# A change to a kernel

A Trainium2 kernel in raw Bass. Each change is traced through the code before it is run; then its result is given, and at the end why.

## The inputs

The reference program's inputs, by name, type and shape:

~~~text
x: float32 [32, 64, 128]
ctx_1024: float32 [32, 1601, 128]
L0_xattn_qkv_w: float32 [384, 128]
L0_xattn_qkv_b: float32 [384]
L0_xattn_sa_out_w: float32 [128, 128]
L0_xattn_sa_out_b: float32 [128]
L0_xattn_in_proj_w: float32 [384, 128]
L0_xattn_in_proj_b: float32 [384]
L0_xattn_mha_out_w: float32 [128, 128]
L0_xattn_mha_out_b: float32 [128]
L0_xattn_lin1_w: float32 [512, 128]
L0_xattn_lin1_b: float32 [512]
L0_xattn_lin2_w: float32 [128, 512]
L0_xattn_lin2_b: float32 [128]
L0_xattn_ln1_g: float32 [128]
L0_xattn_ln1_b: float32 [128]
L0_xattn_ln2_g: float32 [128]
L0_xattn_ln2_b: float32 [128]
L0_xattn_ln3_g: float32 [128]
L0_xattn_ln3_b: float32 [128]
L0_attn_wq: float32 [128, 128]
L0_attn_w_down: float32 [128, 64]
L0_attn_wk_up: float32 [64, 128]
L0_attn_wv_up: float32 [64, 128]
L0_attn_wo: float32 [128, 128]
L0_ffn_gate_weight: float32 [32, 128]
L0_ffn_e_score_correction_bias: float32 [32]
L0_ffn_experts_gate_up: float32 [32, 128, 128]
L0_ffn_experts_down: float32 [32, 128, 64]
L0_ffn_shared_gate_w: float32 [128, 128]
L0_ffn_shared_up_w: float32 [128, 128]
L0_ffn_shared_down_w: float32 [128, 128]
L1_xattn_W_Q: float32 [128, 128]
L1_xattn_b_Q: float32 [128]
L1_xattn_W_K: float32 [128, 128]
L1_xattn_b_K: float32 [128]
L1_xattn_W_V: float32 [128, 128]
L1_xattn_b_V: float32 [128]
L1_xattn_W_O: float32 [128, 128]
L1_xattn_b_O: float32 [128]
L1_attn_Wq: float32 [128, 128]
L1_attn_bq: float32 [128]
L1_attn_Wk: float32 [128, 128]
L1_attn_bk: float32 [128]
L1_attn_Wv: float32 [128, 128]
L1_attn_bv: float32 [128]
L1_attn_Wo: float32 [128, 128]
L1_attn_bo: float32 [128]
L1_attn_Ws1: float32 [128, 64]
L1_attn_bs1: float32 [64]
L1_attn_Ws2: float32 [64, 1]
L1_attn_bs2: float32 [1]
L1_ffn_W_in: float32 [2040, 128]
L1_ffn_b_in: float32 [2040]
L1_ffn_W_out: float32 [128, 2040]
~~~

## The kernel

This version passes the check below. Parts that the changes do not touch are left out, as marked.

~~~python
from contextlib import ExitStack
import numpy as np
import concourse.bass as bass
from concourse import mybir
ALU = mybir.AluOpType
ACT = mybir.ActivationFunctionType
AX = mybir.AxisListType
F32 = mybir.dt.float32
BF16 = mybir.dt.bfloat16
B, S, D, NK = 32, 64, 128, 1601
N = B * S
CH = 512
NC = N // CH
EPS = 1e-5
MASKED = -1e30
E, EI, TOPK, NG, TOPG = 32, 64, 6, 8, 4
GS = E // NG
ROUTE_SCALE = 2.5
TREES, NODES, INNER, LEAVES = 8, 255, 127, 128
FF = 512
SEL_K = 16
RAW = 96
ROWS = 98
TILE = 128
KTILES = [(t * TILE, min(TILE, NK - t * TILE)) for t in range(-(-NK // TILE))]
BIG = 3e38
SLOTS = 4
class Attention:
# ... lines 29 to 75 left out
    def merged(self, main, prep, keys):
        K, V, M, R = ([j for j in self.jobs if j[0] == k] for k in "KVMR")
# ... lines 78 to 80 left out
        n = self.NE
        parts = [[] for _ in range(n)]
        first, steps = FIRST, n - 1 - FIRST
        for i, v in enumerate(V):
            parts[i // 2 if self.H == 16 else i].append(v)
        for i, m in enumerate(M):
            parts[first + i * steps // len(M)].append(m)
        parts[n - 1].append(("Z", 0))
        out = [("S", 0)] if main else []
        for e in range(n):
# ... lines 91 to 94 left out
            if prep:
                out += parts[e]
            if keys and e == n - KSTEP:
                out += K
# ... lines 99 to 105 left out
FIRST, KSTEP = 2, 3
WORK = 3
def bank_plan(att):
    order = [s for s in att.merged(False, True, True) if s[0] in "KVMR"]
    count = [0] * WORK
    plan = {}
    for u in range(2):
        for j, job in enumerate(order):
            bank = (u * len(order) + j) % WORK
            plan[(u, job)] = (bank, count[bank], j)
            count[bank] += 1
    lead = [0] * WORK
    first = []
    for j in range(att.nk):
        bank = plan[(1, ("K", j))][0]
        first.append((bank, lead[bank]))
        lead[bank] += 1
    return plan, count, len(order), lead, first
XA0 = Attention("xa0", 8, True)
SA0 = Attention("sa0", 16, False, masked=True, values_k=64)
XA1 = Attention("xa1", 16, True)
SA1 = Attention("sa1", 16, False, masked=True)
W_PARTS = [("mean", 1), ("centre", D), ("ones", D), ("c_q", D), ("c_k", D), ("c_v", D), ("c_o", D), ("c_wq", D), ("bias", 64),
# ... lines 129 to 140 left out
W_COLS = _o
W_EARLY = W_AT["xa0_v"][0]
B_PARTS = [("ident16", D), ("tree", INNER + LEAVES + 1), ("hm2", 2), ("hm4", 4), ("krow", S), ("qrow", S)]
# ... lines 144 to 147 left out
B_COLS = _o
BIASES = ["c_bq", "c_bk", "c_bv", "c_bo", "g1", "b1", "bq0", "bk0", "bo0", "g2", "b2", "l1b0", "l1b1", "l1b2", "l1b3",
          "l2b", "g3", "b3", "bq1", "bk1", "bo1", "s_bq", "s_bk", "s_bo", "bs1", "bs2", "thr0", "thr1"]
BIAS_AT = {n: i for i, n in enumerate(BIASES)}
assert len(BIASES) <= 64
def kernel_body(nc, xT, ctxT, wpack, bpack, experts, picks, trees, outT):
    ctx = ExitStack()
    with ctx:
        def sb(name, shape, dt):
            return ctx.enter_context(nc.sbuf_tensor(name, shape, dt))
        sems = {}
        def sem(name):
            if name not in sems:
                sems[name] = ctx.enter_context(nc.semaphore(name))
            return sems[name]
        ps = ctx.enter_context(nc.psum_tensor("ps", [128, 8, 512], F32))
        W = sb("W", [128, W_COLS], F32)
        WB = sb("WB", [128, B_COLS], BF16)
        X = sb("X", [128, N], F32)
        T = sb("T", [128, N], F32)
        ABO = sb("ABO", [128, 10240], F32)
        A = ABO[:, 0:N]
        Bt = ABO[:, N:2 * N]
        C = sb("C", [128, N], F32)
        QS = sb("QS", [128, 4, N], BF16)
        HL = sb("HL", [128, 2, N], BF16)
        HLQ = ABO[:, 2 * N:3 * N].bitcast(BF16).rearrange("p (a n) -> p a n", a=2)
        CT = sb("CT", [128, 2, NK], F32)
        KST = sb("KST", [128, 2, 4, NK], BF16)
        KSA = KST[:, :, :, :].rearrange("p a g k -> p (a g k)")[:, 0:4 * N].rearrange("p (g n) -> p g n", g=4)
        KSS = sb("KSS", [128, 2, 4, S], BF16)
        V = sb("V", [128, 2, len(KTILES), 144], F32)
        QW = sb("QW", [128, 2, 16 * S], BF16)
        QSL = sb("QSL", [128, 2, 4, S], BF16)
        Pb = sb("Pb", [128, 2, 1024], F32)
        OE = sb("OE", [128, 2, 320], F32)
        MX = sb("MX", [128, 2, 32], F32)
        MG = sb("MG", [128, 2, 8], F32)
        MH = sb("MH", [128, 2, 8, 2], BF16)
        epst = sb("epst", [128, 1], F32)
        WARM = sb("WARM", [128, 1], F32)
        DEV = sb("DEV", [128, 16], F32)
        COL = sb("COL", [128, 16], F32)
        DEC = sb("DEC", [128, 2, CH], BF16)
        NSB = sb("NSB", [B, 2, S], BF16)
        def w(name, a=0, b=None, rows=128):
            o, n = W_AT[name]
            return W[0:rows, o + a:o + (n if b is None else b)]
        def wb(name, rows=128):
            o, n = B_AT[name]
            return WB[0:rows, o:o + n]
        def bias(name, rows=128):
            o = W_AT["bias"][0] + BIAS_AT[name]
            return W[0:rows, o:o + 1]
        def ck(t, c):
            return t[:, c * CH:(c + 1) * CH]
        def hi_bank(c):
            return ps[:, 4 + c, :]
        def lo_bank(c):
            return ps[:, c, :]
        def spread(role, eng, call, c, ready):
            diag_s, spread_s = sem("diag"), sem("spread")
            n = NC * call + c
            if role == "dve":
                eng.wait_ge(*ready)
                nc.vector.tensor_tensor(ck(C, c).rearrange("p (t q) -> p t q", t=4),
                                        w("ident").unsqueeze(1).broadcast_to([128, 4, 128]),
                                        COL[:, 4 * c:4 * c + 4].unsqueeze(2).broadcast_to([128, 4, 128]), ALU.mult
                                        ).then_inc(diag_s, 1)
            if role == "pe":
                eng.wait_ge(diag_s, n + 1)
                nc.tensor.matmul(hi_bank(c), w("ones"), ck(C, c), start=True, stop=True).then_inc(spread_s, 1)
            return spread_s, NC * call + 1
        def layernorm(role, eng, call, src, dst, ready, gain=None, shift=None):
            mean_s, xc_s, sq_s, var_s, sd_s, rc_s, scaled_s, out_s = (
                sem(f"ln_{k}") for k in ("mean", "centred", "square", "var", "dev", "recip", "scaled", "out"))
            n = call * NC
            rows = call + (call > 0)
            if role == "pe":
                for c in range(NC):
                    if ready is not None:
                        eng.wait_ge(ready[0], ready[1] + c)
                    nc.tensor.matmul(lo_bank(c), w("centre"), ck(src, c), start=True, stop=True).then_inc(mean_s, 1)
                for c in range(NC):
                    eng.wait_ge(sq_s, n + c + 1)
                    for i in range(4):
                        t = 4 * c + i
                        mm = nc.tensor.matmul(hi_bank(c // 2 * 2)[:, t % 8:t % 8 + 1], C[:, t * 128:(t + 1) * 128],
                                              w("mean", 0, 1), start=True, stop=True)
                    if c % 2:
                        mm.then_inc(var_s, 1)
            if role == "dve":
                for c in range(NC):
                    eng.wait_ge(mean_s, n + c + 1)
                    nc.vector.tensor_copy(ck(dst, c), lo_bank(c)).then_inc(xc_s, 1)
            if role == "act":
                nc.scalar.activation(WARM[:, :], epst[:, :], ACT.Sqrt)
                for c in range(NC):
                    eng.wait_ge(xc_s, n + c + 1)
                    nc.scalar.activation(ck(C, c), ck(dst, c), ACT.Square).then_inc(sq_s, 1)
            for h in range(2):
                if role == "act":
                    eng.wait_ge(var_s, 2 * call + h + 1)
                    nc.scalar.activation(DEV[:, 8 * h:8 * h + 8], hi_bank(2 * h)[:, 0:8], ACT.Sqrt, bias=epst[:, 0:1]
                                         ).then_inc(sd_s, 1)
                if role == "dve":
                    eng.wait_ge(sd_s, 2 * call + h + 1)
                    nc.vector.reciprocal(COL[:, 8 * h:8 * h + 8], DEV[:, 8 * h:8 * h + 8]).then_inc(rc_s, 1)
            for c in range(NC):
                spread_s, first = spread(role, eng, rows, c, (rc_s, 2 * call + c // 2 + 1))
            for c in range(NC):
                if role == "dve":
                    eng.wait_ge(xc_s, n + c + 1)
                    eng.wait_ge(spread_s, first + c)
                    if gain is None:
                        nc.vector.tensor_tensor(ck(dst, c), ck(dst, c), hi_bank(c), ALU.mult).then_inc(out_s, 1)
                    else:
                        nc.vector.scalar_tensor_tensor(ck(dst, c), ck(dst, c), bias(gain), hi_bank(c),
                                                       ALU.mult, ALU.mult).then_inc(scaled_s, 1)
                if role == "act" and gain is not None:
                    eng.wait_ge(scaled_s, n - NC + c + 1)
                    nc.scalar.activation(ck(dst, c), ck(dst, c), ACT.Identity, bias=bias(shift)).then_inc(out_s, 1)
            return out_s, n + 1
        def split_rows(role, eng, call, done, stacked, kind):
            stacked_s = sem("stacked")
            if role == "sp":
                eng.wait_ge(done[0], done[1] + NC - 1)
                order, parts = ((0, 0, 1), HLQ) if kind == "q" else ((0, 1, 0), HL)
                for g in range(4):
                    for p, part in enumerate(order):
                        eng.dma_start(stacked[32 * p:32 * p + 32, g, :],
                                      parts[32 * g:32 * g + 32, part, :]).then_inc(stacked_s, 16)
            return stacked_s, (call + 1) * 12 * 16
        def project_split(role, eng, call, weights, bname, ready, parts):
            pe_s, hi_s, lo_s = sem("proj_sum"), sem("proj_hi"), sem("proj_lo")
            n = call * NC
            for c in range(NC):
                if role == "pe":
                    eng.wait_ge(ready[0], ready[1] + c)
                    nc.tensor.matmul(lo_bank(c), weights, ck(T, c), start=True, stop=True).then_inc(pe_s, 1)
                if role == "act":
                    eng.wait_ge(pe_s, n + c + 1)
                    nc.scalar.activation(ck(parts[:, 0, :], c), lo_bank(c), ACT.Identity,
                                         bias=bias(bname)).then_inc(hi_s, 1)
                if role == "dve":
                    eng.wait_ge(hi_s, n + c + 1)
                    nc.vector.scalar_tensor_tensor(ck(parts[:, 1, :], c), lo_bank(c), bias(bname), ck(parts[:, 0, :], c),
                                                   ALU.add, ALU.subtract).then_inc(lo_s, 1)
            return lo_s, n + 1
        def load_context(role, eng, att, item):
            if role == "sp":
                eng.dma_start(CT[:, item, :], ctxT[item]).then_inc(sem(f"cross_ctx{item}"), 16)
        def attention(role, eng, att, part, inputs_ready, src=None, banks_ready=None):
            plan, per_pair, n_jobs, lead, first_keys = bank_plan(att)
            t = att.name
            kind = "cross" if att.cross else "self"
            W_, hg = att.W, att.hg
            Oall = (ABO[:, 6144:6144 + B * att.NO] if att.H == 8 else ABO[:, 0:B * att.NO]).rearrange(
                "p (b o) -> p b o", b=B)
            kst = KST if att.cross else KSS
            s_ctx = [sem(f"{kind}_ctx{i}") for i in range(2)]
            s_q = [sem(f"{kind}_q{i}") for i in range(2)]
            s_kst = [sem(f"{kind}_kst{i}") for i in range(2)]
            s_oout = [sem(f"{kind}_oout{i}") for i in range(2)]
            filled = sem(f"{kind}_filled")
            free = [sem(f"{kind}_free{i}") for i in range(WORK)]
            khi, mx, negm = sem(f"{kind}_khi"), sem(f"{kind}_mx"), sem(f"{kind}_negm")
            qbuilt, scores, exps, pv, oev = (sem(f"{kind}_{k}") for k in ("qbuilt", "scores", "exps", "pv", "oev"))
            ready = sem(f"{kind}_ready")
            kst_dmas = 12 if att.cross else 1
            rows = att.krows if att.masked else RAW
            counted = {}
            if att is SA1 or att is XA1:
                prev = XA0 if att.cross else SA0
                _, prev_pair, prev_jobs, _, _ = bank_plan(prev)
                for name, n in (("filled", prev_jobs), ("khi", prev.nk), ("mx", 2 if prev.cross else 1), ("negm", 1),
                                ("qbuilt", 1), ("scores", prev.NE), ("exps", prev.NE), ("pv", prev.NE), ("oev", 1)):
                    counted[f"{kind}_{name}"] = B * n
                for name, n in (("ctx", 1), ("q", 1), ("kst", kst_dmas), ("oout", 1)):
                    for i in range(2):
                        counted[f"{kind}_{name}{i}"] = B // 2 * 16 * n
                for i in range(WORK):
                    counted[f"{kind}_free{i}"] = B // 2 * prev_pair[i]
                counted[f"{kind}_ready"] = 1
            def base(s):
                return counted.get(s.name, 0)
            def settled(eng, role):
                eng.sem_inc(sem(f"{role}_settled"), 1)
            def half(b):
                if isinstance(b, int):
                    return b % 2, b // 2
                i, k = b
                return k % 2, i + k // 2
            def val(b):
                return b if isinstance(b, int) else b[0] * 2 + b[1]
            def cycle(b, job):
                if job[0] != "K":
                    return b
                return b - 1 if isinstance(b, int) else (b[0], b[1] - 1)
            def at_lead(b, job):
                return job[0] == "K" and isinstance(b, int) and b == 0
            def after_last_keys(b, job):
                return (att.cross and job[0] != "K" and isinstance(b, int) and b == B - 1
                        and plan[(0, job)][2] > plan[(0, ("K", 0))][2])
            def bank_of(b, job):
                if at_lead(b, job):
                    return first_keys[job[1]][0]
                return plan[(half(cycle(b, job))[0], job)][0]
            def filled_at(b, job):
                if at_lead(b, job):
                    return job[1] + 1
                c = cycle(b, job)
                keys = att.nk if after_last_keys(b, job) else 0
                return att.nk + val(c) * n_jobs + plan[(half(c)[0], job)][2] + 1 - keys
            def held_before(b, job):
                if at_lead(b, job):
                    return first_keys[job[1]][1]
                u, pair = half(cycle(b, job))
                bank, before, _ = plan[(u, job)]
                if after_last_keys(b, job):
                    before -= sum(plan[(u, ("K", j))][0] == bank for j in range(att.nk))
                return lead[bank] + pair * per_pair[bank] + before
            def freed_at(b, job):
                return held_before(b, job) + 1
            def is_first(b, n=1):
                return isinstance(b, int) and b < n
# ... lines 374 to 458 left out
            def act_step(main, prep, step):
# ... lines 460 to 478 left out
                if k == "K":
# ... lines 480 to 484 left out
                    eng.wait_ge(filled, base(filled) + filled_at(b, step))
                    nc.scalar.activation(HL[:, 0, c0:c0 + n], ps[:, 5 + bank_of(b, step), 0:n], ACT.Identity,
                                         bias=bias(f"bk{t[-1]}")).then_inc(khi, 1)
                if k == "R" and j == 0:
# ... lines 489 to 493 left out
            def dve_step(main, prep, step):
# ... lines 495 to 500 left out
                if k == "K":
                    c0, n = att.kchunks[j]
                    eng.wait_ge(khi, base(khi) + val(b) * len(att.kchunks) + j + 1)
                    nc.vector.scalar_tensor_tensor(HL[:, 1, c0:c0 + n], pb[:, 0:n], bias(f"bk{t[-1]}"),
                                                   HL[:, 0, c0:c0 + n], ALU.add, ALU.subtract).then_inc(free[bank], 1)
                if k == "V":
                    eng.wait_ge(filled, base(filled) + filled_at(b, step))
# ... lines 508 to 546 left out
            def pool_item(b):
                u, pair = half(b)
                eng.wait_ge(s_q[u], base(s_q[u]) + (pair + 1) * 16)
                if not is_first(b, 2):
                    eng.wait_ge(scores, base(scores) + (val(b) - 1) * att.NE)
                settled(eng, role)
                hm = wb("hm2" if hg == 2 else "hm4", rows=rows)
                out = QW[0:rows, u, 0:W_].rearrange("p (g h q) -> p g h q", g=4, h=hg)
                q4 = QSL[0:rows, u, :, :].unsqueeze(2).broadcast_to([rows, 4, hg, S])
                m4 = hm.unsqueeze(1).unsqueeze(3).broadcast_to([rows, 4, hg, S])
                nc.gpsimd.tensor_tensor(out, q4, m4, ALU.mult).then_inc(qbuilt, 1)
            def sp_context(b):
                u, pair = half(b)
                if not is_first(b, 2):
                    bb = b - 2 if isinstance(b, int) else (b[0] - 1, b[1])
                    last_v = ("V", len(att.vjobs) - 1)
                    eng.wait_ge(filled, base(filled) + filled_at(bb, last_v))
                    settled(eng, role)
                if not att.cross:
                    kk = att.values_k
                    eng.dma_start(CT[0:kk, u, 0:S], src[0:kk, bass.ds(val(b) * S, S)]).then_inc(s_ctx[u], 16)
                elif not is_first(b, 2):
                    eng.dma_start(CT[:, u, :], ctxT[val(b)]).then_inc(s_ctx[u], 16)
            def sp_queries(b):
                u, pair = half(b)
                if not is_first(b, 2):
                    eng.wait_ge(qbuilt, base(qbuilt) + val(b) - 1)
                    settled(eng, role)
                eng.dma_start(QSL[0:rows, u, :, :], QS[0:rows, :, bass.ds(val(b) * S, S)]).then_inc(s_q[u], 16)
            def sp_keys(b):
                u, pair = half(b)
                if not att.cross:
                    if not is_first(b, 2):
                        eng.wait_ge(scores, base(scores) + (val(b) - 1) * att.NE)
                        settled(eng, role)
                    eng.dma_start(KSS[0:rows, u, :, :], KSA[0:rows, :, bass.ds(val(b) * S, S)]).then_inc(s_kst[u], 16)
            def sp_stack(b):
                u, pair = half(b)
                if not is_first(b, 2):
                    eng.wait_ge(scores, base(scores) + (val(b) - 1) * att.NE)
                    settled(eng, role)
                for j in range(max(0, 4 - WORK), 4):
                    eng.wait_ge(free[bank_of(b, ("K", j))], base(free[bank_of(b, ("K", j))]) + freed_at(b, ("K", j)))
                    settled(eng, role)
                for p, part in enumerate((0, 1, 0)):
                    for g in range(4):
                        ins = eng.dma_start(KST[32 * p:32 * p + 32, u, g, :], HL[32 * g:32 * g + 32, part, 0:NK])
                        ins.then_inc(s_kst[u], 16)
            def sp_out(b):
                u, pair = half(b)
                eng.wait_ge(oev, base(oev) + val(b) + 1)
                settled(eng, role)
                eng.dma_start(Oall[:, val(b), :] if isinstance(b, int) else Oall[:, bass.ds(val(b), 1), :],
                              OE[:, u, 0:att.NO] if isinstance(b, int) else OE[:, u, 0:att.NO].unsqueeze(1)
                              ).then_inc(s_oout[u], 16)
            step_of = {"pe": pe_step, "act": act_step, "dve": dve_step}
            if part == "first" and att.cross:
                if role in step_of:
                    for j in range(att.nk):
                        step_of[role](None, 0, ("K", j))
                if role == "sp":
                    sp_stack(0)
                return None
            if part == "first":
                if role == "sp":
                    eng.wait_ge(*inputs_ready)
                    eng.wait_ge(sem("mask_rows"), 16 * (2 if att is SA0 else 2 + 8))
# ... lines 614 to 623 left out
            if role == "pe" and att is not SA1:
                eng.wait_ge(sem("ones_set"), 3)
            if role == "sp" or (role == "pool" and att.cross):
                eng.wait_ge(*inputs_ready)
            if role in step_of:
                f = step_of[role]
                def item(main, prep, keys):
                    for step in att.merged(main is not None, prep is not None, keys is not None):
                        f(main, keys if step[0] == "K" else prep, step)
# ... lines 633 to 640 left out
            if role == "pool":
# ... lines 642 to 644 left out
                with eng.Fori(1, B // 2) as i:
                    pool_item((i, 0))
                    pool_item((i, 1))
            if role == "sp":
                def sp_item(main, ahead):
                    if ahead is not None:
                        sp_context(ahead)
                        sp_queries(ahead)
                        if not is_first(ahead):
                            sp_stack(ahead)
                    if main is not None:
                        sp_out(main)
                def sp_self(main, ahead):
                    if ahead is not None:
                        sp_context(ahead)
                        sp_queries(ahead)
                    if main is not None:
                        sp_out(main)
                    if ahead is not None:
                        sp_keys(ahead)
# ... lines 665 to 688 left out
        def attention_out(role, eng, att, call, wname, den, bname, dst, residual):
# ... lines 690 to 695 left out
            nb = CH // S
            n = call * NC
            more = sum(att.blocks) - 2
            sel_before = NC * sum(sum(a.blocks) - 2 for a in (XA0, SA0, XA1)[:call])
            ms, quad = W_AT["m_sel"][0], W_AT["quad"][0]
            flat = CT[:, :, :].rearrange("p a n -> p (a n)")
            REC = flat[:, 0:CH]
            def own(c):
                return flat[:, (c + 1) * CH:(c + 2) * CH]
            def sel(r, c):
                return ck(C, c) if r == 0 else Pb[:, c // 2, c % 2 * CH:(c % 2 + 1) * CH]
            def bank(r, c):
                return lo_bank(c) if r == 0 else hi_bank(c)
            def block(r, h, c):
                return Oall[:, nb * c:nb * (c + 1), att.bases[r] + h * S:att.bases[r] + (h + 1) * S]
            def by_item(x):
                return x.rearrange("p (b q) -> p b q", b=nb)
            for c in range(NC):
                if role == "act":
                    if c == 0:
                        for s in s_oout:
# ... lines 717 to 741 left out
            if role == "dve":
                eng.wait_ge(den_s, n + NC)
                nc.vector.reciprocal(REC, ps[:, 4, :]).then_inc(rec_s, 1)
            if role == "act":
                eng.wait_ge(rec_s, call + 1)
                for c in range(NC):
                    nc.scalar.activation(own(c), REC, ACT.Copy, scale=W[:, quad + c:quad + c + 1]).then_inc(own_s, 1)
            def spread_heads(c):
                eng.wait_ge(own_s, n + c + 1)
                for r in range(2):
                    nc.tensor.matmul(bank(r, c), w(den, 64 + r * D, 64 + (r + 1) * D), own(c),
                                     start=True, stop=True).then_inc(spread_s, 1)
# ... lines 754 to 779 left out
        def diagonal_attention(role, eng, ready):
# ... lines 781 to 783 left out
            for c in range(NC):
                if role == "pe":
                    eng.wait_ge(ready[0], ready[1] + c)
                    nc.tensor.matmul(lo_bank(c), w("c_q"), ck(T, c), start=True, stop=True).then_inc(s["q"], 1)
                    nc.tensor.matmul(hi_bank(c), w("c_k"), ck(T, c), start=True, stop=True).then_inc(s["k"], 1)
                if role == "act":
                    eng.wait_ge(s["q"], c + 1)
                    nc.scalar.activation(ck(A, c), lo_bank(c), ACT.Identity, bias=bias("c_bq")).then_inc(s["qev"], 1)
# ... lines 792 to 796 left out
            for c in range(NC):
                if role == "pe":
# ... lines 799 to 804 left out
                    if c % 2:
                        mm.then_inc(s["s"], 1)
                if role == "act":
                    eng.wait_ge(s["v"], c + 1)
                    nc.scalar.activation(ck(Bt, c), lo_bank(c), ACT.Identity, bias=bias("c_bv")).then_inc(s["vev"], 1)
            for h in range(2):
                cols = slice(8 * h, 8 * h + 8)
                if role == "dve":
# ... lines 813 to 816 left out
                    nc.vector.scalar_tensor_tensor(COL[:, cols], hi_bank(2 * h)[:, 0:8], root, DEV[:, cols],
                                                   ALU.mult, ALU.subtract).then_inc(s["rel"], 1)
                if role == "act":
                    eng.wait_ge(s["rel"], h + 1)
                    nc.scalar.activation(COL[:, cols], COL[:, cols], ACT.Exp).then_inc(s["e"], 1)
# ... lines 822 to 844 left out
        def dense_ff(role, eng, ready):
            s = {k: sem(f"ff_{k}") for k in ("h", "relu", "y", "out")}
            nf = FF // D
            for f in range(nf + 1):
                for c in range(NC):
                    buf = Bt if f % 2 == 0 else C
                    if f < nf:
                        if role == "pe":
# ... lines 853 to 856 left out
                            nc.tensor.matmul(hi_bank(c), w("lin1", f * D, (f + 1) * D), ck(T, c),
                                             start=True, stop=True).then_inc(s["h"], 1)
                        if role == "act":
                            if f >= 2:
                                eng.wait_ge(s["y"], (f - 2) * NC + c + 1)
# ... lines 862 to 876 left out
        def add_to_stream(role, eng, ready):
            s = sem("l0_added")
            if role == "dve":
                for c in range(NC):
                    eng.wait_ge(ready[0], ready[1] + c)
                    nc.vector.tensor_tensor(ck(X, c), ck(X, c), ck(T, c), ALU.add).then_inc(s, 1)
            return s, 1
        def rotary(role, eng, call, wname, rows, srcT, ready, parts):
            s = {k: sem(f"rot_{k}") for k in ("pe", "cos", "sin", "rot", "hi", "lo")}
            n = call * NC
            o = W_AT["rope"][0]
            nb = CH // S
            for c in range(NC):
# ... lines 890 to 895 left out
                if role == "dve":
                    def tab(k):
                        return W[:, o + k * S:o + (k + 1) * S].unsqueeze(1).broadcast_to([128, nb, S])
                    eng.wait_ge(s["pe"], n + c + 1)
                    if call:
                        eng.wait_ge(s["lo"], c + 1)
                    nc.vector.tensor_tensor(ck(A, c).rearrange("p (b q) -> p b q", b=nb),
# ... lines 903 to 909 left out
                    nc.vector.tensor_tensor(ck(A, c), ck(A, c), ck(Bt, c), ALU.add).then_inc(s["rot"], 1)
                if role == "act":
                    eng.wait_ge(s["rot"], n + c + 1)
                    nc.scalar.activation(ck(parts[:, 0, :], c), ck(A, c), ACT.Copy).then_inc(s["hi"], 1)
                if role == "pool":
                    eng.wait_ge(s["hi"], n + c + 1)
                    nc.gpsimd.tensor_tensor(ck(parts[:, 1, :], c), ck(A, c), ck(parts[:, 0, :], c),
                                            ALU.subtract).then_inc(s["lo"], 1)
            return s["lo"], n + 1
        def moe_stage(role, eng, ready):
            s = {k: sem(f"moe_{k}") for k in ("logit", "score", "chain", "parts", "turned", "weights", "gu", "gate",
                                             "hid", "mid", "down", "out", "xhi", "xlo", "whi", "wlo")}
            NT = N // 128
            at = [0]
            def area(n):
                at[0] += n
                return ABO[:, at[0] - n:at[0]]
            SC = area(NT * E).rearrange("p (t e) -> p t e", t=NT)
            SFC = area(NT * E).rearrange("p (t e) -> p t e", t=NT)
            GSC = area(NT * 12).rearrange("p (t e) -> p t e", t=NT)
            GM8 = area(NT * 8).rearrange("p (t e) -> p t e", t=NT)
            GR = area(NT * 12).rearrange("p (t e) -> p t e", t=NT)
            GM = area(NT * 8).rearrange("p (t e) -> p t e", t=NT)
            MK = area(NT * 34).rearrange("p (t e) -> p t e", t=NT)
            MK8 = area(NT * 8).rearrange("p (t e) -> p t e", t=NT)
            MR = area(NT * 34).rearrange("p (t e) -> p t e", t=NT)
            TW = area(NT * E).rearrange("p (t e) -> p t e", t=NT)
            SM = area(NT)
            CBS = area(NT * E).bitcast(BF16).rearrange("p (t e) -> p t e", t=NT)
            CTT = HL[0:2 * E, 0, :]
            assert at[0] <= 2 * N
            XP = HLQ
            WP = ABO[:, 3 * N:3 * N + SLOTS * 2 * D].bitcast(BF16).rearrange("p (s a n) -> p s a n", s=SLOTS, a=2)
            if role == "pe":
# ... lines 944 to 948 left out
                mm.then_inc(s["logit"], 1)
            if role == "act":
                eng.wait_ge(s["logit"], 1)
                nc.scalar.activation(SC, ps[:, 0, :].rearrange("p (t e) -> p t e", t=NT), ACT.Sigmoid
# ... lines 953 to 961 left out
            if role == "dve":
                n = [0]
                def link(ins, wait=True):
                    n[0] += 1
                    ins.then_inc(s["chain"], 1)
                    if wait:
                        eng.wait_ge(s["chain"], n[0])
# ... lines 969 to 993 left out
                link(nc.vector.tensor_copy(CBS[:, :, 0:E], TW))
                nc.vector.tensor_tensor(CBS[:, :, E:2 * E], TW, CBS[:, :, 0:E], ALU.subtract).then_inc(s["parts"], 1)
            if role == "act":
                eng.wait_ge(s["turned"], 1)
                for i in range(2):
                    nc.scalar.activation(CTT[:, i * 1024:(i + 1) * 1024], ps[0:2 * E, 6 + i, :].bitcast(BF16), ACT.Copy
                                         ).then_inc(s["weights"], 1)
            NI = E // 2 + 1
            loads = [sem(f"moe_load{i}") for i in range(SLOTS)]
            def ew(item_slot, k):
                if item_slot is None:
                    return w("shared", k * D, (k + 1) * D)
                return CT[:, item_slot // 2, (item_slot % 2 * 3 + k) * D:(item_slot % 2 * 3 + k + 1) * D]
            def unit(sweep, item, cc):
                return (item + sweep * NI) * 2 + cc
            def up(sweep, item, slot, cc):
# ... lines 1010 to 1020 left out
                else:
                    if cc == 0:
                        eng.wait_ge(s["wlo"], sweep * (NI - 1) + item)
                    for k in range(2):
                        for i, (a, b) in enumerate(((0, 0), (1, 0), (0, 1))):
                            nc.tensor.matmul(ps[:, 2 + 2 * k + cc, :], WP[:, slot, a, k * D:(k + 1) * D],
                                             ck(XP[:, b, :], 2 * sweep + cc), start=(i == 0), stop=(i == 2))
                    mm = nc.tensor.matmul(ps[:, 6 + cc, :], HL[0:2 * E, 1, slot * 128:(slot + 1) * 128],
                                          ck(CTT, 2 * sweep + cc), start=True, stop=True)
                mm.then_inc(s["gu"], 1)
            def down(sweep, item, slot, cc, last=False):
                if slot is None and sweep:
                    eng.wait_ge(s["out"], cc + 1)
                eng.wait_ge(s["hid"], unit(sweep, item, cc) + 1)
                nc.tensor.matmul(ps[:, cc, :], ew(slot, 2), Pb[:, 1, cc * CH:(cc + 1) * CH],
                                 start=(slot is None), stop=last).then_inc(s["down"], 1)
            def pe_item(sweep, item, slot, prev, prev_slot):
                for cc in range(2):
                    up(sweep, item, slot, cc)
                    down(sweep, prev, prev_slot, cc)
            def raw(slot):
                return CT[:, slot // 2, slot % 2 * 3 * D:(slot % 2 * 3 + 2) * D]
            def act_parts(sweep, item, slot):
                if not isinstance(item, int) or item > SLOTS:
                    eng.wait_ge(s["down"], unit(sweep, item, 0) - 2 * SLOTS + 2)
                elif sweep:
                    eng.wait_ge(s["down"], unit(sweep, item, 0) - 2 * SLOTS)
                eng.wait_ge(loads[slot], (sweep * (NI - 1) * 32 // SLOTS) + ((item - 1 - slot) * (32 // SLOTS)) + 32)
                nc.scalar.activation(WP[:, slot, 0, :], raw(slot), ACT.Copy).then_inc(s["whi"], 1)
            def pool_parts(sweep, item, slot):
                eng.wait_ge(s["whi"], sweep * (NI - 1) + item)
                eng.sem_inc(sem("pool_settled"), 1)
                nc.gpsimd.tensor_tensor(WP[:, slot, 1, :], raw(slot), WP[:, slot, 0, :], ALU.subtract
                                        ).then_inc(s["wlo"], 1)
            def act_item(sweep, item):
                for cc in range(2):
                    eng.wait_ge(s["gu"], unit(sweep, item, cc) + 1)
                    nc.scalar.activation(Pb[:, 0, cc * CH:(cc + 1) * CH], ps[:, 2 + cc, :], ACT.Silu
                                         ).then_inc(s["gate"], 1)
            def dve_item(sweep, item, shared=False):
                for cc in range(2):
                    h = Pb[:, 1, cc * CH:(cc + 1) * CH]
                    eng.wait_ge(s["gate"], unit(sweep, item, cc) + 1)
                    if sweep or not (isinstance(item, int) and item == 0):
                        eng.wait_ge(s["down"], unit(sweep, item, cc) - 1)
                    ins = nc.vector.tensor_tensor(h, ps[:, 4 + cc, :], Pb[:, 0, cc * CH:(cc + 1) * CH], ALU.mult)
                    if not shared:
                        ins.then_inc(s["mid"], 1)
                        eng.wait_ge(s["mid"], unit(sweep, item, cc) + 1 - 2 * (sweep + 1))
                        ins = nc.vector.tensor_tensor(h, h, ps[:, 6 + cc, :], ALU.mult)
                    ins.then_inc(s["hid"], 1)
            def sp_item(sweep, item, slot):
                if not isinstance(item, int):
                    eng.wait_ge(s["down"], unit(sweep, item, 0) - 2 * SLOTS + 2)
                elif sweep:
                    eng.wait_ge(s["down"], unit(sweep, item, 0) - 2 * SLOTS)
                eng.dma_start(CT[:, slot // 2, slot % 2 * 3 * D:(slot % 2 + 1) * 3 * D], experts[item - 1]
                              ).then_inc(loads[slot], 16)
                eng.dma_start(HL[0:2 * E, 1, slot * 128:(slot + 1) * 128], picks[item - 1]).then_inc(loads[slot], 16)
            if role == "sp":
                eng.wait_ge(ready[0], ready[1])
            for sweep in range(2):
                if role == "pe":
                    up(sweep, 0, None, 0)
                    up(sweep, 0, None, 1)
                    if sweep == 0:
                        eng.wait_ge(s["parts"], 1)
                        for t in range(NT):
                            tr = nc.tensor.transpose(ps[0:2 * E, 6 + t // 8, :].bitcast(BF16)[:, t % 8 * 128:(t % 8 + 1) * 128],
# ... lines 1090 to 1097 left out
                    for cc in range(2):
                        down(sweep, NI - 1, SLOTS - 1, cc, last=True)
                if role == "act":
                    act_parts(sweep, 1, 0)
                    act_item(sweep, 0)
# ... lines 1103 to 1117 left out
                if role == "dve":
# ... lines 1119 to 1122 left out
                    for cc in range(2):
                        eng.wait_ge(s["down"], unit(sweep, NI - 1, cc) + 1)
                        x = ck(X, 2 * sweep + cc)
                        nc.vector.tensor_tensor(x, x, ps[:, cc, :], ALU.add).then_inc(s["out"], 1)
                if role == "sp":
                    for k in range(SLOTS):
                        sp_item(sweep, k + 1, k)
# ... lines 1130 to 1133 left out
        def tree_stage(role, eng, ready):
# ... lines 1135 to 1137 left out
            WOFF = (0, INNER, NODES, NODES + D, NODES + 2 * D)
            TCOLS = WOFF[4] + 2
            tree_c = B_AT["tree"][0]
            def tw(slot, k, rows=128, cols=128):
                o = slot % 2 * TCOLS + WOFF[k]
                return CT[0:rows, slot // 2, o:o + cols]
            def unit(sweep, tree, cc):
                return (tree + sweep * TREES) * 2 + cc
            def logits(sweep, tree, slot, cc):
                if cc == 0:
                    eng.wait_ge(loads[slot], loads_before + sweep * 16 * TREES // SLOTS + (tree - slot) * (16 // SLOTS) + 16)
                x = ck(T, 2 * sweep + cc)
                nc.tensor.matmul(ps[0:INNER, 2 + cc, :], tw(slot, 0, cols=INNER), x, start=True, stop=True)
                nc.tensor.matmul(ps[:, 4 + cc, :], tw(slot, 1), x, start=True, stop=True).then_inc(s["log"], 1)
            def paths(sweep, tree, cc):
                eng.wait_ge(s["dec"], unit(sweep, tree, cc) + 1)
                nc.tensor.matmul(ps[0:INNER, 6, :], WB[0:INNER, tree_c:tree_c + INNER], DEC[0:INNER, cc, :],
                                 start=True, stop=True)
                nc.tensor.matmul(ps[:, 7, :], WB[0:INNER, tree_c + INNER:tree_c + NODES], DEC[0:INNER, cc, :],
                                 start=True, stop=True).then_inc(s["path"], 1)
            def down(sweep, tree, slot, cc, first=False, last=False):
                eng.wait_ge(s["msk"], (unit(sweep, tree, cc) + 1) * 2)
                if first and sweep:
                    eng.wait_ge(s["out"], cc + 1)
                nc.tensor.matmul(ps[:, cc, :], tw(slot, 2, rows=INNER), Pb[0:INNER, cc, 0:CH], start=first, stop=False)
                nc.tensor.matmul(ps[:, cc, :], tw(slot, 3), Pb[:, cc, CH:2 * CH], start=False, stop=last
                                 ).then_inc(s["down"], 1)
            def pe_tree(sweep, tree, slot, first=False, last=False):
                logits(sweep, tree, slot, 0)
                if not first:
                    down(sweep, tree - 1, (slot - 1) % SLOTS, 1, first=(isinstance(tree, int) and tree == 1))
                paths(sweep, tree, 0)
                logits(sweep, tree, slot, 1)
                down(sweep, tree, slot, 0, first=(isinstance(tree, int) and tree == 0), last=last)
                paths(sweep, tree, 1)
            def biases(slot, leaf, rows):
                o = slot % 2 * TCOLS + WOFF[4] + leaf
                return CT[0:rows, slot // 2, o:o + 1]
            def act_tree(sweep, tree, slot):
                for cc in range(2):
                    n = unit(sweep, tree, cc)
                    eng.wait_ge(s["log"], n + 1)
                    if sweep or not (isinstance(tree, int) and tree == 0):
                        eng.wait_ge(s["down"], n - 1)
                    nc.scalar.activation(Pb[0:INNER, cc, 0:CH], ps[0:INNER, 2 + cc, :], ACT.Silu,
                                         bias=biases(slot, 0, INNER))
                    nc.scalar.activation(Pb[:, cc, CH:2 * CH], ps[:, 4 + cc, :], ACT.Silu, bias=biases(slot, 1, 128)
                                         ).then_inc(s["acts"], 1)
            def dve_tree(sweep, tree, slot):
                for cc in range(2):
                    n = unit(sweep, tree, cc)
                    eng.wait_ge(s["acts"], n + 1)
                    nc.vector.tensor_scalar(DEC[0:INNER, cc, :], ps[0:INNER, 2 + cc, :], biases(slot, 0, INNER), 0.0,
                                            ALU.add, ALU.is_gt).then_inc(s["dec"], 1)
                    eng.wait_ge(s["path"], n + 1)
                    for k, rows, thr in ((0, INNER, "thr0"), (1, 128, "thr1")):
                        h = Pb[0:rows, cc, k * CH:(k + 1) * CH]
                        nc.vector.scalar_tensor_tensor(h, ps[0:rows, 6 + k, :], bias(thr, rows), h, ALU.is_ge,
                                                       ALU.mult).then_inc(s["msk"], 1)
            def sp_tree(sweep, tree, slot):
                if sweep or tree >= SLOTS:
                    eng.wait_ge(s["down"], unit(sweep, tree, 0) - 2 * SLOTS + 2)
                eng.dma_start(CT[:, slot // 2, slot % 2 * TCOLS:(slot % 2 + 1) * TCOLS], trees[tree]
                              ).then_inc(loads[slot], 16)
            if role == "sp":
                eng.wait_ge(ready[0], ready[1])
            if role == "pe":
                for c in range(NC):
                    eng.wait_ge(ready[0], ready[1] + c)
            for sweep in range(2):
                if role == "pe":
                    for tree in range(TREES):
                        pe_tree(sweep, tree, tree % SLOTS, first=(tree == 0), last=(tree == TREES - 1))
                    down(sweep, TREES - 1, (TREES - 1) % SLOTS, 1, last=True)
                if role == "act":
                    for tree in range(TREES):
                        act_tree(sweep, tree, tree % SLOTS)
                if role == "dve":
                    for tree in range(TREES):
                        dve_tree(sweep, tree, tree % SLOTS)
                    for cc in range(2):
                        eng.wait_ge(s["down"], unit(sweep, TREES - 1, cc) + 1)
                        x = ck(X, 2 * sweep + cc)
                        nc.vector.tensor_tensor(x, x, ps[:, cc, :], ALU.add).then_inc(s["out"], 1)
                if role == "sp":
                    for tree in range(TREES):
                        sp_tree(sweep, tree, tree % SLOTS)
            return s["out"], 1
        def choice_stage(role, eng, ready):
            s = {k: sem(f"ch_{k}") for k in ("h", "relu", "i", "imp", "rows", "chain", "not")}
            if role == "pe":
# ... lines 1229 to 1231 left out
                for c in range(NC):
                    eng.wait_ge(s["relu"], c + 1)
                    nc.tensor.matmul(ps[0:1, 4 + c, :], w("ws2", rows=64), A[0:64, c * CH:(c + 1) * CH],
                                     start=True, stop=True).then_inc(s["i"], 1)
            if role == "act":
                for c in range(NC):
                    eng.wait_ge(s["h"], c + 1)
# ... lines 1239 to 1244 left out
            IM = C[0:B, 0:S]
            TOP = [C[0:B, 64 + 8 * i:72 + 8 * i] for i in range(2)]
            LEFT = [C[0:B, 128 + S * i:128 + S * (i + 1)] for i in range(2)]
            if role == "sp":
                eng.wait_ge(s["imp"], NC)
                eng.dma_start(IM, Bt[0:1, :].rearrange("a (b q) -> a b q", b=B)).then_inc(s["rows"], 16)
                eng.wait_ge(s["not"], 2)
                for k, stacked in enumerate((KSA, QS)):
                    for g in range(4):
                        eng.dma_start(stacked[98:99, g, :].rearrange("a (b q) -> a b q", b=B), NSB[:, k, :]
                                      ).then_inc(sem("mask_rows"), 16)
            if role == "dve":
# ... lines 1257 to 1267 left out
        def program(role, eng):
            first_w, stream, rest_w = sem("loaded_first"), sem("loaded_stream"), sem("loaded_rest")
            if role == "sp":
                eng.dma_start(W[:, 0:W_EARLY], wpack[:, 0:W_EARLY]).then_inc(first_w, 16)
                load_context(role, eng, XA0, 0)
# ... lines 1273 to 1278 left out
            if role == "pool":
# ... lines 1280 to 1282 left out
                nc.gpsimd.memset(QS[96:98, :, :].rearrange("p g n -> p (g n)"), 0.0).then_inc(sem("ones_set"), 1)
            if role == "act":
                eng.wait_ge(sem("eps_set"), 1)
            eng.wait_ge(first_w, 16)
# ... lines 1287 to 1292 left out
            eng.wait_ge(rest_w, 32)
            q_lo = project_split(role, eng, 0, w("c_wq"), "bq0", s, HLQ)
            s = split_rows(role, eng, 0, q_lo, QS, "q")
            attention(role, eng, XA0, "rest", s, None, (q_lo[0], q_lo[1] + NC - 1))
# ... lines 1297 to 1300 left out
            s = add_to_stream(role, eng, s)
            if role == "sp":
                for stacked, row in ((KSA, "krow"), (QS, "qrow")):
                    eng.dma_start(stacked[98:99, :, :].rearrange("a g (b q) -> a (g b) q", b=B),
                                  wb(row, rows=1).unsqueeze(1).broadcast_to([1, 4 * B, S])).then_inc(sem("mask_rows"), 16)
            s = layernorm(role, eng, 4, X, T, s)
            q_lo = rotary(role, eng, 0, "sa0_q", D, T, s, HLQ)
            s = split_rows(role, eng, 1, q_lo, QS, "q")
            lat_pe, lat = sem("lat_pe"), sem("lat_out")
            if role == "pe":
                for c in range(NC):
                    eng.wait_ge(q_lo[0], q_lo[1] + c)
                    nc.tensor.matmul(lo_bank(c)[0:64, :], w("down"), ck(T, c), start=True, stop=True).then_inc(lat_pe, 1)
            if role == "act":
                for c in range(NC):
                    eng.wait_ge(lat_pe, c + 1)
                    nc.scalar.activation(C[0:64, c * CH:(c + 1) * CH], lo_bank(c)[0:64, :], ACT.Copy).then_inc(lat, 1)
            k_lo = rotary(role, eng, 1, "sa0_k", 64, C, (lat, 1), HL)
            if role == "sp":
                eng.wait_ge(lat, NC)
            attention(role, eng, SA0, "first", s, C)
# ... lines 1322 to 1326 left out
            if role == "pe":
                eng.wait_ge(s[0], NC)
            if role == "sp":
                eng.wait_ge(s[0], NC)
            load_context(role, eng, XA1, 0)
            load_context(role, eng, XA1, 1)
            attention(role, eng, XA1, "first", None)
            s = layernorm(role, eng, 6, X, T, s)
            q_lo = project_split(role, eng, 1, w("xa1_q"), "bq1", s, HLQ)
            s = split_rows(role, eng, 3, q_lo, QS, "q")
            attention(role, eng, XA1, "rest", s, None, (q_lo[0], q_lo[1] + NC - 1))
            s = attention_out(role, eng, XA1, 2, "xa1_o", "den16", "bo1", X, X)
            s = layernorm(role, eng, 7, X, T, s)
            s = choice_stage(role, eng, s)
            q_lo = project_split(role, eng, 2, w("sa1_q"), "s_bq", s, HLQ)
            s = split_rows(role, eng, 4, q_lo, QS, "q")
            if role == "pe":
                eng.wait_ge(q_lo[0], q_lo[1] + NC - 1)
            k_lo = project_split(role, eng, 3, w("sa1_k"), "s_bk", (sem("ln_out"), 7 * NC + 1), HL)
            s = split_rows(role, eng, 5, k_lo, KSA, "k")
            attention(role, eng, SA1, "first", s, T)
# ... lines 1348 to 1354 left out
        def _(eng):
            program("pe", eng)
        @block.vector
        def _(eng):
            program("dve", eng)
        @block.scalar
        def _(eng):
            program("act", eng)
        @block.gpsimd
        def _(eng):
            program("pool", eng)
        @block.sync
        def _(eng):
            res, s = program("sp", eng)
            stored = sem("stored")
            eng.wait_ge(s[0], s[1] + NC - 1)
            eng.dma_start(outT, res[:, :]).then_inc(stored, 16)
            eng.wait_ge(stored, 16)
def _values(att, wv, bv):
    wa = np.zeros((wv.shape[0], att.NV), wv.dtype)
    ba = np.zeros((128, att.NV), wv.dtype)
    for r, quad, h0, nh, v0, oc in att.groups:
        for i in range(nh):
            a, h = v0 + i * (att.d + 1), h0 + i
            wa[:, a:a + att.d] = wv[:, h * att.d:(h + 1) * att.d]
            if bv is not None:
                ba[:, a:a + att.d] = bv[h * att.d:(h + 1) * att.d][None, :]
            ba[:, a + att.d] = 1.0
    return wa, ba
def _outputs(att, wo):
    out = np.zeros((128, 2, D), wo.dtype)
    for r, quad, h0, nh, v0, oc in att.groups:
        for i in range(nh):
            a = 32 * quad + i * (att.d + 1)
            out[a:a + att.d, r] = wo[(h0 + i) * att.d:(h0 + i + 1) * att.d]
    return out.reshape(128, 2 * D)
def _denominators(att):
    pick = np.zeros((128, 2, 32), np.float32)
    spread = np.zeros((4, 32, 2, D), np.float32)
    for r, quad, h0, nh, v0, oc in att.groups:
        for i in range(nh):
            a = 32 * quad + i * (att.d + 1)
            pick[a + att.d, r, h0 + i] = 1.0
            if h0 + i == 0:
                pick[a + att.d, r, att.H:] = 1.0
            spread[:, h0 + i, r, a:a + att.d] = 1.0
    return np.concatenate([pick.reshape(128, 64), spread.reshape(128, 2 * D)], axis=1)
def _tree_paths():
    path = np.zeros((128, NODES + 1), np.float32)
    need = np.zeros(NODES, np.float32)
    for n in range(NODES):
        k = n
        while k > 0:
            parent, right = (k - 1) // 2, (k - 1) % 2
            path[parent, n] = 1.0 if right else -1.0
            need[n] += right
            k = parent
    return path, need - 0.5
def kernel(**inputs):
# ... lines 1414 to 1421 left out
    def put(name, a):
        o, n = W_AT[name]
        a = np.asarray(a)
        assert a.shape[1] == n, (name, a.shape, n)
        wp[:a.shape[0], o:o + n] = a
    bs = np.zeros((128, 64), z)
    def put_bias(name, a):
        bs[:len(a), BIAS_AT[name]] = a
# ... lines 1430 to 1531 left out
    def put16(name, a):
        o, n = B_AT[name]
        bp[:a.shape[0], o:o + n] = a
# ... lines 1535 to 1545 left out
    for name, a in (("xT", xT), ("ctxT", ctxT), ("wpack", wp), ("bpack", bp), ("experts", experts), ("picks", picks),
# ... lines 1547 to 1549 left out
        args.append(nc.dram_tensor(name, a.shape, mybir.dt.from_np(a.dtype), kind="ExternalInput").ap())
    args.append(nc.dram_tensor("outT", (D, N), F32, kind="ExternalOutput").ap())
# ... lines 1552 to 1555 left out
~~~

## The check

Each version is built for the chip and then run in the instruction-level simulator with its race detector on. The run must end, and the outputs must be finite and agree with the reference within bounds. A version can fail by a data race, a semaphore race, a deadlock, NaN or inf, wrong values, a read of memory that it has not written, or a refusal by the build. The simulator fills memory that was never written with NaN and refuses most reads of bytes that still belong to an earlier tile. The race detector takes semaphore waits and drains, with what follows from them, as order. Queue order serves between TensorE's matmuls and transposes, except in the row-tile case below; on another engine it does not order a compute instruction's write after an earlier compute instruction's read, whatever the distance. It also counts as data races, when nothing orders them, two engines on one PSUM bank and 32-partition quadrant, reads included; two matmuls from different row tiles of one tiling mode into one bank and quadrant; and two Pool instructions in which different Q7 cores both read or both write the same 16 partitions, the cores being counted from each operand's start partition. A wait on an engine's compute instruction covers its earlier compute instructions. Most reads of SBUF or PSUM bytes last written under another tensor's name are refused, padding included.

## Change 1, to the kernel above

~~~diff
--- before.py
+++ after.py
@@ -270,10 +270,10 @@
             return out_s, n + 1
         def split_rows(role, eng, call, done, stacked, kind):
             stacked_s = sem("stacked")
-            if role == "sp":
+            order, parts = ((0, 0, 1), HLQ) if kind == "q" else ((0, 1, 0), HL)
+            if role in ("sp", "act"):
                 eng.wait_ge(done[0], done[1] + NC - 1)
-                order, parts = ((0, 0, 1), HLQ) if kind == "q" else ((0, 1, 0), HL)
-                for g in range(4):
+                for g in ((0, 1) if role == "sp" else (2, 3)):
                     for p, part in enumerate(order):
                         eng.dma_start(stacked[32 * p:32 * p + 32, g, :],
                                       parts[32 * g:32 * g + 32, part, :]).then_inc(stacked_s, 16)
~~~

### Trace

1. The diff is one hunk, in `split_rows`.
   - `order, parts` moves above the role test.
   - The test becomes `if role in ("sp", "act")`.
   - SP keeps g = 0, 1 and ACT takes g = 2, 3.
   - Touched: sources HLQ or HL, destinations QS or KSA, and the semaphore `stacked`. The returned `(call + 1) * 12 * 16` stays. No buffer grows.

2. Coverage and counts. SP issues 2 g × 3 p = 6 DMAs, and ACT issues 6. Each increments by 16, so a call still adds 192. The destinations `stacked[32p:32p+32, g, :]` are disjoint by g and p, and all 12 (g, p) pairs are issued once. Call totals are 192, 384, 576, 768, 960, 1152. They match the returned values.

3. Is a DMA from the scalar queue legal? The Trainium skill's DMA page says transfers issued from SP or ACT are both hardware-generated, on the same 16 engines. There is no cast (BF16 to BF16) and no PSUM operand. Legal.

4. Can ACT hang at `eng.wait_ge(done[0], done[1] + NC - 1)`? For call 0, `proj_lo` must reach 4. DVE raises it after ACT's four `proj_hi` activations, which precede this wait on ACT. For call 1, `rot_lo` reaches 4 through Pool, after ACT's four `hi` copies, also earlier on ACT. No cycle.

5. Are the sources complete before ACT's reads? The high part is written by ACT and the low part by DVE or Pool. The final lo increment follows the waits on every `hi`, so both are covered.

6. Are the old readers of QS and KSA finished? The SP reads of QS in an attention raise `s_q`, Pool waits on it and builds QW, and PE consumes that ahead of the attention's output. The next q split lies behind that chain through layernorm and projection. The row-98 writes and the rows 96:98 memset use other partitions than 0..95. That closes.

7. Now the semaphore, with two independent issuers. Which waits on `stacked` exist? XA0 "rest" waits for 192 on SP and Pool. SA0 "first" waits through `eng.wait_ge(*inputs_ready)` on SP with s from call 1, so for 384. The printed `attention(role, eng, SA0, "first", s, C)` stands before the call whose index is 2; that call is in lines 1322 to 1326, left out, but `k_lo` into HL is computed before "first", the index 2 is the only one missing, and call 3 is printed later.

8. Is call 1 closed before call 2 can increment? Before the change, SP issued both calls. Its 384 wait in "first" came ahead of call 2 in its own stream, so only 24 DMAs had been issued when it was met.

9. After the change, ACT issues its share of call 1, runs the `lat` copies and rotary call 1's `hi` copies, then waits for `rot_lo` at 4 + 4 = 8. Does anything in that chain depend on SP's 384 wait? `lat_pe` comes from PE after `q_lo`. Rotary call 1 uses PE, DVE, ACT and Pool, and its printed waits are on `rot_*` and `lat`. None names `stacked` or a semaphore that SP raises after its wait.

10. Numbers: `stacked` is 192 after call 0. SP's call 1 share brings 96, ACT's call 1 share 96, ACT's call 2 share 96. The value 384 can be made from ACT's 96 + 96 while SP's six transfers for g = 0, 1 are outstanding. SP would then load QSL from an incomplete QS. The DMA page of the Trainium skill warns of this: a wait can pass because a later DMA's completions fill the count, since completion is not FIFO.

11. Could "first" hold ACT back? Lines 614 to 623 are left out; the printed part has SP waiting there. An ACT step depending on SP's loads might order call 2 behind the wait, but no printed line shows one.

12. Other pairs of calls. Calls 4 and 5 have no wait between them, and the later wait is for the full 1152. Call 2 to 3 and call 3 to 4 are separated by an entire attention, whose output needs SP's work after its wait. Call 0 to 1 is the same. These close.

13. Forecast: the exposed place is SP's wait for 384 in SA0 "first". ACT's call 2 increments are unordered with it by any printed line, so different increments can meet it. A semaphore race is expected first; early reads of QS would be its consequence. The remaining doubt is an unseen ACT dependence in "first".

Verdict before the run: it fails with a semaphore race (chance of passing: 20 in 100).

### Result

The version failed with a semaphore race.

~~~text
SemaphoreRace: Activation (I-8941) increments semaphore 152:stacked from 400 to 416 and is not ordered after SP (I-10631)'s wait for it >= 384, which can be met by SP (I-10623) (incremented it to 208), Activation (I-8918) (incremented it to 224), SP (I-10624) (incremented it to 240), Activation (I-8919) (incremented it to 256), SP (I-10625) (incremented it to 272), Activation (I-8920) (incremented it to 288), SP (I-10626) (incremented it to 304), Activation (I-8921) (incremented it to 320), SP (I-10627) (incremented it to 336), Activation (I-8922) (incremented it to 352), SP (I-10628) (incremented it to 368), Activation (I-8923) (incremented it to 384) and also by Activation (I-8918) (incremented it to 224), SP (I-10624) (incremented it to 240), Activation (I-8919) (incremented it to 256), SP (I-10625) (incremented it to 272), Activation (I-8920) (incremented it to 288), SP (I-10626) (in
~~~

## Trying a fix

Step 10 found it: Activation's I-8941, the increment from 400 to 416, belongs to call 2 and can replace a call 1 increment in SP's 384 wait (I-10631). Each issuer needs all of the previous call's counts before adding more.

~~~diff
--- before.py
+++ after.py
@@ -273,4 +273,6 @@
             order, parts = ((0, 0, 1), HLQ) if kind == "q" else ((0, 1, 0), HL)
             if role in ("sp", "act"):
+                if call:
+                    eng.wait_ge(stacked_s, call * 12 * 16)
                 eng.wait_ge(done[0], done[1] + NC - 1)
                 for g in ((0, 1) if role == "sp" else (2, 3)):
~~~

Call 2's increments now follow every increment counted by 384, so they cannot replace one. Both issuers wait, which also orders SP's call 5 increments after the 960 that ACT awaits. No wait needs the peer's share of the same call, so no cycle appears. Totals and semaphores stay the same, and the 1152 wait still covers calls 4 and 5. An access conflict hidden behind the first fault remains possible. Chance of passing: 88 in 100.

The patched version passed the check.

The pass confirms that the added `call * 12 * 16` waits close the reported race and build no deadlock; the patched version was not run on a chip. The patch cures the fault. The wait that decides is Activation's at call 2, whose place rests on left-out lines. At call 5 both issuers give up the overlap with call 4's transfers, which the race did not require. The waits were not tested separately.

## Why change 1 failed

Rule: an increment that a wait did not count is safe when it is ordered after the wait, or after the increments that the wait counted. The Trainium skill's DMA page gives the ground: completions of a later transfer can fill a shared count.

Before the change SP issued both splits, and its own wait stood between them.

On a chip the early pass would let `sp_queries` load from QS rows for g = 0, 1 that have not landed. That is real harm when the timing falls so, and the DMA page reports such stale reads; for this kernel it is not run.

The trace in hindsight. Steps 8 to 10 decided it, and they hold. Steps 7 and 11 rested partly on left-out lines: the call with index 2 and the body of "first". The message settles step 11's doubt: nothing there orders Activation's next increments after SP's wait. Step 6 relied on attention lines partly left out; the patched version, with the same QS and KSA writes, passed the check. The early QS read in step 10 is a consequence that the message does not report. The patched version rules it out, because Activation adds nothing for call 2 until all twelve transfers of call 1 have landed.

To carry over. When a change spreads transfers counted by one running semaphore over two issuing engines, check for each wait whether the other engine's next increments are ordered after that wait, or after all the increments it counts. Either order is enough; with neither, the wait races.
